# A change to a kernel

A Trainium2 kernel in Tile for eight cores. Each change is traced through the code before it is run; then its result is given, and at the end why.

## The inputs

From the reference program:

~~~python
kernel_name = 'mk_seq_preln_d1_jaxref_r4_7fe4c6'
~~~

The reference program's inputs, by name, type and shape, before any split over the cores:

~~~text
L0_attn_x: bfloat16 [2, 4096, 256]
L0_attn_ln1_g: bfloat16 [256]
L0_attn_ln1_b: bfloat16 [256]
L0_attn_wq: bfloat16 [256, 256]
L0_attn_wk: bfloat16 [256, 256]
L0_attn_wv: bfloat16 [256, 256]
L0_attn_wo: bfloat16 [256, 256]
L0_attn_ln2_g: bfloat16 [256]
L0_attn_ln2_b: bfloat16 [256]
L0_attn_w1: bfloat16 [256, 1024]
L0_attn_w2: bfloat16 [1024, 256]
L0_ffn_CB: bfloat16 [256, 256]
L0_ffn_SCB: bfloat16 [256]
L0_ffn_bias: bfloat16 [256]
~~~

## The kernel

This version passes the check below.

~~~python
import ml_dtypes
import numpy as np
from concourse import bass, mybir
from concourse.libnrt import ArmIdentity
from concourse.replica_groups import get_dma_mask_from_physical
BF = mybir.dt.bfloat16
F32 = mybir.dt.float32
I8 = mybir.dt.int8
AF = mybir.ActivationFunctionType
OP = mybir.AluOpType
ET = mybir.EngineType
EPS = 1e-5
def input_shard_spec():
    return {"L0_attn_x": ("core_a", ("core_b", "hbm"), None)}
def _target(arm, rank):
    base = arm.logical - arm.logical % 8
    for k in range(128):
        a = ArmIdentity(k, n=128)
        if a.logical == base + rank:
            return a.pa
    raise AssertionError
def _consts():
    ident = np.eye(128, dtype=np.float32)
    p = np.arange(128)
    blk = (p[:, None] // 16 == p[None, :] // 16).astype(np.float32)
    hm = np.zeros((128, 2, 16), np.float32)
    for c in range(2):
        hm[p, c, c * 8 + p // 16] = 1.0
    cen = np.concatenate([ident - 1.0 / 256.0, np.full((128, 128), -1.0 / 256.0, np.float32)], axis=1)
    row = (p[:, None] == 0) * np.ones((1, 128), np.float32)
    return np.concatenate([ident, blk, hm.reshape(128, -1), row, cen], axis=1).astype(ml_dtypes.bfloat16)
def _sel():
    sel = np.zeros((64, 4, 2, 128), np.float32)
    for t in range(4):
        for c in range(2):
            for d in range(128):
                sel[t * 16 + c * 8 + d // 16, t, c, d] = 1.0
    return sel.reshape(64, -1).astype(ml_dtypes.bfloat16)
def kernel(tc, ins, outs):
    nc = tc.nc
    x = ins["L0_attn_x"]
    out = outs[0]
    NT = 8
    CHUNKS = [(0, 1), (1, 2), (3, 2), (5, 2), (7, 1)]
    NCH = len(CHUNKS)
    table = nc.inline_tensor(_consts())
    seltab = nc.inline_tensor(_sel())
    with (
        tc.sbuf_pool(name="const", bufs=1) as cp,
        tc.sbuf_pool(name="act", bufs=1) as ap,
        tc.sbuf_pool(name="work", bufs=3) as wp,
        tc.psum_pool(name="ps", bufs=2) as pp,
    ):
        def mm_tile(shape, name, dt=F32):
            return pp.tile(shape, dt, name=name, tag="mm", bufs=3)
        def tp_tile(name):
            return pp.tile([128, 1024], BF, name=name, tag="tp", bufs=2)
        def ff_tile(shape, name):
            return pp.tile(shape, F32, name=name, tag="ff", bufs=3)
        kvmine = cp.tile([128, 132], F32, name="kvmine")
        kvall = cp.tile([128, 3, 132], F32, name="kvall")
        kvx = [kvmine[:, 0:128].bitcast(BF)] + [kvall[:, i, 0:128].bitcast(BF) for i in range(3)]
        recv = [cp.tile([128, 7, n, 256], BF, name=f"recv{i}") for i, (t0, n) in enumerate(CHUNKS)]
        xt = ap.tile([128, NT, 256], BF, name="xt")
        xv = x[0].rearrange("(p t) d -> p t d", p=128)
        cb = cp.tile([128, 672], BF, name="cbf")
        row1 = cb[:, 288:416]
        cen = cb[:, 416:672]
        sel = cp.tile([64, 1024], BF, name="sel")
        zsel = ap.tile([128, 2, 16], BF, name="zsel")
        hm = cb[:, 256:288].rearrange("p (c h) -> p c h", c=2)
        ident = cb[:, 0:128]
        blkm = cb[:, 128:256]
        vec = cp.tile([4, 128], BF, name="vec")
        vec2 = cp.tile([6, 128], BF, name="vec2")
        brow = cp.tile([128, 256], BF, name="brow")
        ones = cp.tile([128, 512], BF, name="ones")
        mhalf = cp.tile([128, 16], F32, name="mhalf")
        cst = cp.tile([128, 4], F32, name="cst")
        cols = cp.tile([128, 4], F32, name="cols")
        b1b = cp.tile([128, 2], BF, name="b1b")
        g2b = cp.tile([128, 4], F32, name="g2b")
        scbs = cp.tile([128, 2], F32, name="scbs")
        mv = ap.tile([128, NT, 2], F32, name="mv1")
        lg = ap.tile([128, NT], F32, name="lg")
        r01 = ap.tile([128, NT], F32, name="r01")
        tw = ap.tile([128, NT], F32, name="tw")
        rr = ap.tile([128, NT], F32, name="rr")
        shift = ap.tile([128, NT], F32, name="shift")
        n1 = ap.tile([128, NT, 256], BF, name="n1")
        uT = ap.tile([128, 2, 1024], BF, name="uT")
        phk = ap.tile([128, NT, 256], BF, name="phk")
        phq = ap.tile([128, 2, 1024], BF, name="phq")
        phn = ap.tile([128, 2, 1024], BF, name="phn")
        Gs = ap.tile([128, 2, 256], BF, name="Gs")
        bv = cp.tile([128, 2], F32, name="bv")
        Bm = cp.tile([128, 2, 128], BF, name="Bm")
        Qs = cp.tile([128, 2, 256], F32, name="Qs")
        cws = cp.tile([128, 2, 256], BF, name="cws")
        cm_ = cp.tile([128, 2], F32, name="cm_")
        cT = cp.tile([128, 2, 256], BF, name="cT")
        zall = ap.tile([128, 2], F32, name="zall")
        z2 = ap.tile([128, 2], F32, name="z2")
        zblk = ap.tile([128, 2, 128], BF, name="zblk")
        Ps = ap.tile([128, 2, 256], BF, name="Ps")
        def loadw(name, kc, n, eng):
            t = cp.tile([128, kc, n], BF, name="w_" + name)
            eng.dma_start(out=t[:], in_=ins[name][:].rearrange("(c p) n -> p c n", p=128))
            return t
        def loadv(v, i, name):
            nc.gpsimd.dma_start(out=v[2 * i:2 * i + 2, :], in_=ins[name][:].rearrange("(c d) -> c d", c=2))
        def stats1(c):
            stats(xt[:, 2 * c:2 * c + 2, :], mv[:, 2 * c:2 * c + 2, :], 2)
        def lnexp(c):
            s = slice(2 * c, 2 * c + 2)
            nc.scalar.activation(lg[:, s], mv[:, s, 1], AF.Ln, bias=cst[:, 0:1], scale=1.0 + EPS)
            nc.scalar.activation(r01[:, s], lg[:, s], AF.Exp, scale=-0.5)
        def norm1(c):
            for t in (2 * c, 2 * c + 1):
                nc.vector.tensor_scalar(n1[:, t, :], xt[:, t, :], mv[:, t, 0:1], r01[:, t:t + 1], op0=OP.subtract, op1=OP.mult)
        tps = {}
        kps = {}
        eks = {}
        def trans1(c):
            tp = tp_tile("tp")
            tps[c] = tp[:, 0:512].rearrange("p (h n) -> p h n", h=2)
            for i in range(2):
                for h in range(2):
                    nc.tensor.transpose(tps[c][:, h, 128 * i:128 * i + 128], n1[:, 2 * c + i, 128 * h:128 * h + 128], ident)
        def evac1(c):
            for h in range(2):
                if h == 1:
                    nc.vector.tensor_scalar(uT[:, h, 256 * c:256 * c + 256], tps[c][:, h, :], cols[:, h:h + 1], cols[:, 2 + h:3 + h], op0=OP.mult, op1=OP.add)
                else:
                    nc.scalar.activation(uT[:, h, 256 * c:256 * c + 256], tps[c][:, h, :], AF.Identity, bias=cols[:, 2 + h:3 + h], scale=cols[:, h:h + 1])
        def kmm1(c):
            kps[c] = mm_tile([128, 2, 256], "kp")
        def kmm(c):
            kp = kps[c]
            for i in range(2):
                nc.tensor.matmul(kp[:, i, :], row1, ones[:, 0:256], start=True, stop=False)
                for h in range(2):
                    nc.tensor.matmul(kp[:, i, :], uT[:, h, 256 * c + 128 * i:256 * c + 128 * i + 128], wk[:, h, :], start=False, stop=(h == 1))
        def kexp(c):
            eks[c] = wp.tile([128, 2, 256], BF, name="ek")
            nc.scalar.activation(eks[c][:], kps[c][:], AF.Exp, bias=cst[:, 2:3])
        def kphi(c):
            nc.vector.scalar_tensor_tensor(phk[:, 2 * c:2 * c + 2, :], kps[c][:], 1.0, eks[c][:], op0=OP.max, op1=OP.min)
        def gmm(c):
            for t in (2 * c, 2 * c + 1):
                for h in range(2):
                    nc.tensor.matmul(G[h][:], n1[:, t, 128 * h:128 * h + 128], phk[:, t, :], start=(t == 0), stop=(t == NT - 1))
        qps, eqs = {}, {}
        def qmm(n, m):
            qp = mm_tile([128, 512], "qp")
            qps[n, m] = qp
            nc.tensor.matmul(qp[:], row1, ones[:, 0:512], start=True, stop=False)
            for h in range(2):
                nc.tensor.matmul(qp[:], wq[:, h, 128 * m:128 * m + 128], uT[:, h, 512 * n:512 * n + 512], start=False, stop=(h == 1))
        def qexp(n, m):
            eqs[n, m] = wp.tile([128, 512], BF, name="eq")
            nc.scalar.activation(eqs[n, m][:], qps[n, m][:], AF.Exp, bias=cst[:, 2:3])
        def qphi(n, m):
            nc.vector.scalar_tensor_tensor(phq[:, m, 512 * n:512 * n + 512], qps[n, m][:], 1.0, eqs[n, m][:], op0=OP.max, op1=OP.min)
        dps, rds = {}, {}
        def warm(dst, k):
            for _ in range(k):
                nc.tensor.matmul(dst, ones[:, 0:128], ones[:, 0:dst.shape[1]], start=True, stop=True)
        def den0(k):
            t0, n = CHUNKS[k]
            dps[k] = ff_tile([128, 2, 128 * n], "dp")
            for c in range(2):
                nc.tensor.matmul(dps[k][:, c, :], zblk[:, c, :], phq[:, c, 128 * t0:128 * (t0 + n)], start=True, stop=True)
        def den0act(k):
            n = CHUNKS[k][1]
            ld = wp.tile([128, 2, 128 * n], F32, name=f"ld{n}")
            nc.scalar.activation(ld[:], dps[k][:], AF.Ln, bias=cst[:, 1:2])
            rds[k] = ap.tile([128, 2, 128 * n], BF, name=f"rd{k}")
            nc.scalar.activation(rds[k][:], ld[:], AF.Exp, scale=-1.0)
        dht, rTs = {}, {}
        def denh(j):
            dht[j] = ff_tile([128, 4, 16], "dh")
            for i in range(4):
                t = 4 * j + i
                for c in range(2):
                    nc.tensor.matmul(dht[j][:, i, :], phq[:, c, 128 * t:128 * t + 128], zsel[:, c, :], start=(c == 0), stop=(c == 1))
        def denhact(j):
            ld = wp.tile([128, 64], F32, name="ldh")
            nc.scalar.activation(ld[:], dht[j][:].rearrange("p a b -> p (a b)"), AF.Ln, bias=cst[:, 1:2])
            dht[j] = wp.tile([128, 64], BF, name="rdh")
            nc.scalar.activation(dht[j][:], ld[:], AF.Exp, scale=-1.0)
        def denht(j):
            tp = tp_tile("tph")
            nc.tensor.transpose(tp[0:64, 0:128], dht[j][:], ident)
            rTs[j] = ap.tile([64, 128], BF, name=f"rT{j}")
            nc.vector.tensor_copy(rTs[j][:], tp[0:64, 0:128])
        def denb(k):
            t0, n = CHUNKS[k]
            rds[k] = ff_tile([128, 2, 128 * n], "db")
            for c in range(2):
                for i in range(n):
                    j, u = divmod(t0 + i, 4)
                    nc.tensor.matmul(rds[k][:, c, 128 * i:128 * i + 128], sel[:, 256 * u + 128 * c:256 * u + 128 * c + 128], rTs[j][:], start=True, stop=True)
        def denmul(k):
            t0, n = CHUNKS[k]
            ts = slice(128 * t0, 128 * (t0 + n))
            nc.vector.tensor_tensor(phn[:, :, ts], phq[:, :, ts], rds[k][:], op=OP.mult)
        S = [dict() for _ in range(NCH)]
        def stats(src, dst, n):
            st = [wp.tile([128, 6], F32, name=f"st{i}") for i in range(n)]
            for i in range(n):
                nc.vector.bn_stats(st[i][:], src[:, i, :])
            for i in range(n):
                nc.vector.bn_aggr(dst[:, i, :], st[i][:])
        def rstd(mv_t, n):
            e = wp.tile([128, n], F32, name=f"e{n}")
            r = wp.tile([128, n], F32, name=f"r{n}")
            nc.gpsimd.tensor_scalar(e[:], mv_t[:, :, 1], EPS, None, op0=OP.add)
            nc.gpsimd.tensor_tensor(r[:], e[:], mhalf[:, 0:n], op=OP.pow)
            return r
        def yalloc(c):
            S[c]["yp"] = mm_tile([128, CHUNKS[c][1], 256], "yp")
        def ymm(c):
            t0, n = CHUNKS[c]
            if "yp" not in S[c]:
                yalloc(c)
            yp = S[c]["yp"]
            for i in range(n):
                t = t0 + i
                for h in range(2):
                    nc.tensor.matmul(yp[:, i, :], phn[:, h, 128 * t:128 * t + 128], Ps[:, h, :], start=(h == 0), stop=(h == 1))
        def x2i(c, i):
            t0, n = CHUNKS[c]
            if i == 0:
                S[c]["x2"] = wp.tile([128, n, 256], BF, name=f"x2_{n}")
                S[c]["m2"] = wp.tile([128, n, 2], F32, name=f"m2_{n}")
            t = t0 + i
            nc.vector.scalar_tensor_tensor(S[c]["x2"][:, i, :], xt[:, t, :], rr[:, t:t + 1], S[c]["yp"][:, i, :], op0=OP.mult, op1=OP.add)
        def x2(c):
            t0, n = CHUNKS[c]
            for i in range(n):
                x2i(c, i)
            stats(S[c]["x2"], S[c]["m2"], n)
        def rstd_act(c):
            n = CHUNKS[c][1]
            e = wp.tile([128, n], F32, name=f"e{n}")
            S[c]["r2"] = r = wp.tile([128, n], F32, name=f"r{n}")
            nc.scalar.activation(e[:], S[c]["m2"][:, :, 1], AF.Ln, bias=cst[:, 3:4])
            nc.scalar.activation(r[:], e[:], AF.Exp, scale=-0.5)
        def pool2(c):
            t0, n = CHUNKS[c]
            if "r2" not in S[c]:
                S[c]["r2"] = rstd(S[c]["m2"], n)
            S[c]["sx"] = sx = wp.tile([128, n, 256], BF, name=f"sx_{n}")
            nc.gpsimd.tensor_tensor(sx[:], S[c]["x2"][:], xt[:, t0:t0 + n, :], op=OP.add)
        def norm2(c):
            t0, n = CHUNKS[c]
            S[c]["n2"] = n2 = wp.tile([128, n, 256], BF, name=f"n2_{n}")
            for i in range(n):
                nc.vector.tensor_scalar(n2[:, i, :], S[c]["x2"][:, i, :], S[c]["m2"][:, i, 0:1], S[c]["r2"][:, i:i + 1], op0=OP.subtract, op1=OP.mult)
        def transn(c, key):
            t0, n = CHUNKS[c]
            tp = tp_tile("tpn")
            v = tp[:, 0:256 * n].rearrange("p (h n) -> p h n", h=2)
            S[c]["tp" + key] = v
            for i in range(n):
                for h in range(2):
                    nc.tensor.transpose(v[:, h, 128 * i:128 * i + 128], S[c][key][:, i, 128 * h:128 * h + 128], ident)
        def evach(c):
            t0, n = CHUNKS[c]
            S[c]["hT"] = hT = wp.tile([128, 2, 128 * n], BF, name=f"hT_{n}")
            for h in range(2):
                if c == 0:
                    nc.vector.tensor_scalar(hT[:, h, :], S[c]["tpn2"][:, h, :], g2b[:, h:h + 1], g2b[:, 2 + h:3 + h], op0=OP.mult, op1=OP.add)
                else:
                    nc.scalar.activation(hT[:, h, :], S[c]["tpn2"][:, h, :], AF.Identity, bias=g2b[:, 2 + h:3 + h], scale=g2b[:, h:h + 1])
        def groups(c):
            return 2 * CHUNKS[c][1]
        def ff1(c, g):
            t0, n = CHUNKS[c]
            per = 4 // n
            hT = S[c]["hT"]
            if ("fp", g) not in S[c]:
                S[c]["fp", g] = ff_tile([128, per, 128 * n], "fp")
            fp = S[c]["fp", g]
            for j in range(per):
                f = g * per + j
                for h in range(2):
                    nc.tensor.matmul(fp[:, j, :], w1[:, h, 128 * f:128 * f + 128], hT[:, h, :], start=(h == 0), stop=(h == 1))
        def quant(c, g):
            t0, n = CHUNKS[c]
            per = 4 // n
            if g % 2 == 0:
                S[c]["qi"] = wp.tile([128, 2 * per, 128 * n], I8, name=f"qi_{n}")
            u = g % 2
            nc.vector.tensor_scalar(S[c]["qi"][:, u * per:u * per + per, :], S[c]["fp", g][:], 127.0, -128.0, op0=OP.min, op1=OP.max)
        def gelu(c, g2):
            t0, n = CHUNKS[c]
            per = 4 // n
            if g2 == 0:
                S[c]["ge"] = wp.tile([128, 8, 128 * n], BF, name=f"ge_{n}", bufs=2)
            nc.scalar.activation(S[c]["ge"][:, 2 * g2 * per:2 * (g2 + 1) * per, :], S[c]["qi"][:], AF.Gelu_apprx_tanh, scale=0.1)
        def ff2(c):
            t0, n = CHUNKS[c]
            S[c]["x4p"] = x4p = mm_tile([128, n, 256], "x4p")
            ge = S[c]["ge"]
            for i in range(n):
                nc.tensor.matmul(x4p[:, i, :], ident, S[c]["sx"][:, i, :], start=True, stop=False)
                for f in range(8):
                    nc.tensor.matmul(x4p[:, i, :], ge[:, f, 128 * i:128 * i + 128], w2[:, f, :], start=False, stop=(f == 7))
        def evac4(c):
            t0, n = CHUNKS[c]
            S[c]["x4"] = wp.tile([128, n, 256], BF, name=f"x4_{n}")
            for i in range(n):
                nc.scalar.activation(S[c]["x4"][:, i, :], S[c]["x4p"][:, i, :], AF.Identity, bias=shift[:, t0 + i:t0 + i + 1])
        def stats4(c):
            t0, n = CHUNKS[c]
            S[c]["m3"] = m3 = wp.tile([128, n, 2], F32, name=f"m3_{n}")
            stats(S[c]["x4"], m3, n)
        def pool4(c):
            n = CHUNKS[c][1]
            S[c]["r3"] = rstd(S[c]["m3"], n)
            t0 = CHUNKS[c][0]
            S[c]["x4b"] = wp.tile([128, n, 256], F32, name=f"x4b_{n}")
            nc.gpsimd.tensor_tensor(S[c]["x4b"][:], S[c]["x4"][:], brow[:].unsqueeze(1).to_broadcast([128, n, 256]), op=OP.add)
        def evaca(c):
            t0, n = CHUNKS[c]
            S[c]["aT"] = aT = wp.tile([128, 2, 128 * n], BF, name=f"aT_{n}")
            nc.scalar.copy(aT[:], S[c]["tpx4"])
        def cbmm(c):
            t0, n = CHUNKS[c]
            S[c]["op"] = op_ = mm_tile([128, n, 256], "op_")
            for i in range(n):
                for h in range(2):
                    nc.tensor.matmul(op_[:, i, :], S[c]["aT"][:, h, 128 * i:128 * i + 128], cT[:, h, :], start=(h == 0), stop=(h == 1))
        def evaco(c):
            t0, n = CHUNKS[c]
            S[c]["ot"] = ot = wp.tile([128, n, 256], BF, name=f"ot_{n}")
            for i in range(n):
                nc.vector.scalar_tensor_tensor(ot[:, i, :], S[c]["op"][:, i, :], S[c]["r3"][:, i:i + 1], S[c]["x4b"][:, i, :], op0=OP.mult, op1=OP.add)
        ov = out[:].rearrange("b s d -> (b s) d").rearrange("(r p t) d -> p r t d", r=8, p=128)
        def send(cc, c):
            t0, n = CHUNKS[c]
            ts = slice(t0, t0 + n)
            ot = S[c]["ot"]
            for arm in tc.SwitchCoreId([ET.Pool, ET.SP], n=128):
                rank = arm.logical % 8
                if rank == 0:
                    cc.wait_inc(cc.sems[1 + c], 3 * 16 + 4 * 8, acquire=[recv[c][:]])
                    nc.sync.dma_start(out=ov[:, 1:8, ts, :], in_=recv[c][:])
                else:
                    pa = _target(arm, 0)
                    cc.remote_dma(recv[c][:, rank - 1, :, :], ot[:], remote_sem=cc.sems[1 + c], pid=pa.pnc, routing_id=pa.rid,
                                  dma_engine_mask=get_dma_mask_from_physical(arm.pa.phys, pa.phys))
        with tc.manual_schedule():
            for i in range(2):
                nc.sync.dma_start(out=xt[:, 2 * i:2 * i + 2, :], in_=xv[:, 2 * i:2 * i + 2, :])
            nc.gpsimd.dma_start(out=cb[:], in_=table[:])
            nc.scalar.preload_act_table_set("natural_log_exp_and_others")
            for i, n in enumerate(("L0_attn_ln1_g", "L0_attn_ln1_b")):
                nc.scalar.dma_start(out=vec[2 * i:2 * i + 2, :], in_=ins[n][:].rearrange("(c d) -> c d", c=2))
            wk = loadw("L0_attn_wk", 2, 256, nc.scalar)
            for i in range(2, 4):
                nc.sync.dma_start(out=xt[:, 2 * i:2 * i + 2, :], in_=xv[:, 2 * i:2 * i + 2, :])
            for i, n in enumerate(("L0_attn_ln2_g", "L0_attn_ln2_b", "L0_ffn_SCB")):
                loadv(vec2, i, n)
            nc.gpsimd.dma_start(out=brow[:], in_=ins["L0_ffn_bias"][:].unsqueeze(0).to_broadcast([128, 256]))
            wv = loadw("L0_attn_wv", 2, 256, nc.sync)
            wq = loadw("L0_attn_wq", 2, 256, nc.sync)
            wo = loadw("L0_attn_wo", 2, 256, nc.sync)
            cw = loadw("L0_ffn_CB", 2, 256, nc.sync)
            nc.sync.dma_start(out=sel[:], in_=seltab[:])
            w1 = loadw("L0_attn_w1", 2, 1024, nc.sync)
            w2 = loadw("L0_attn_w2", 8, 256, nc.sync)
            gwv = cp.tile([128, 2, 256], BF, name="gwv")
            nc.vector.memset(cst[:, 0:1], EPS * EPS)
            nc.vector.memset(cst[:, 1:2], 1e-6)
            nc.vector.memset(cst[:, 2:3], -1.0)
            nc.vector.memset(ones[:], 1.0)
            nc.vector.memset(mhalf[:], -0.5)
            wps = mm_tile([128, 512], "wps")
            for _ in range(9):
                nc.tensor.matmul(wps[:], ones[:, 0:128], ones[:], start=True, stop=True)
            nc.vector.memset(cst[:, 3:4], EPS)
            stats1(0)
            lnexp(0)
            vps = ff_tile([128, 512], "vps").bitcast(BF)
            nc.tensor.transpose(vps[:, 0:4], vec[:], ident[0:4, 0:4])
            stats1(1)
            nc.vector.tensor_copy(cols[:], vps[:, 0:4])
            norm1(0)
            lnexp(1)
            trans1(0)
            nc.vector.tensor_copy(b1b[:], cols[:, 2:4])
            stats1(2)
            evac1(0)
            for c in range(2):
                nc.gpsimd.tensor_scalar(gwv[:, c, :], wv[:, c, :], cols[:, c:c + 1], None, op0=OP.mult)
            norm1(1)
            trans1(1)
            kmm1(0)
            warm(kps[0][:, 0, :], 8)
            kmm(0)
            lnexp(2)
            stats1(3)
            evac1(1)
            kexp(0)
            norm1(2)
            trans1(2)
            kmm1(1)
            warm(kps[1][:, 0, :], 4)
            kmm(1)
            lnexp(3)
            evac1(2)
            kexp(1)
            norm1(3)
            trans1(3)
            G = [ff_tile([128, 256], "G0"), ff_tile([128, 256], "G1")]
            kphi(0)
            kmm1(2)
            kmm(2)
            evac1(3)
            gmm(0)
            kexp(2)
            kphi(1)
            kmm1(3)
            kmm(3)
            kexp(3)
            gmm(1)
            kphi(2)
            gmm(2)
            qmm(0, 0)
            kphi(3)
            gmm(3)
            zp = ff_tile([128, 2], "zp")
            for h in range(2):
                for t in range(NT):
                    nc.tensor.matmul(zp[:, h:h + 1], phk[:, t, 128 * h:128 * h + 128], ones[:, 0:1], start=(t == 0), stop=(t == NT - 1))
            nc.vector.tensor_copy(Gs[:, 0, :], G[0][:])
            nc.scalar.copy(Gs[:, 1, :], G[1][:])
            nc.vector.tensor_copy(kvmine[:, 128:130], zp[:])
            kvp = mm_tile([128, 2, 128], "kvp")
            for c in range(2):
                for h in range(2):
                    nc.tensor.matmul(kvp[:, c, :], gwv[:, h, 128 * c:128 * c + 128], Gs[:, h, 128 * c:128 * c + 128], start=(h == 0), stop=(h == 1))
            for c in range(2):
                nc.vector.tensor_tensor(kvx[0][:, 128 * c:128 * c + 128], kvp[:, c, :], blkm, op=OP.mult)
            qmm(0, 1)
            qexp(0, 0)
            qexp(0, 1)
            nc.gpsimd.tensor_scalar(tw[:], mv[:, :, 1], EPS, None, op0=OP.add)
            nc.gpsimd.tensor_tensor(rr[:], tw[:], mhalf[:, 0:NT], op=OP.pow)
        cm = tc.collective(
            replica_groups=[list(range(8))],
            shared_outs=[kvall[:]] + [t[:] for t in recv],
            sems=1 + NCH,
        )
        with cm as cc:
            for arm in tc.SwitchCoreId([ET.Pool], n=128):
                rank = arm.logical % 8
                dsts = []
                for d in (1, 2, 3):
                    pa = _target(arm, rank ^ d)
                    dsts.append(bass.Dst(kvall[:, d - 1, 0:130], rid=pa.rid, pnc=pa.pnc, write_sem=cc.sems[0].sem))
                cc.remote_dma_fused([bass.RemoteDMATransfer(dma_engine_mask=0xFFFF, srcs=[kvmine[:, 0:130]], dsts=dsts)])
            cc.wait_inc(cc.sems[0], 48, acquire=[kvall[:]])
            with tc.manual_schedule():
                qmm(1, 0)
                qexp(1, 0)
                qphi(0, 0)
                bvp = ff_tile([128, 512], "bvp")
                for m in range(2):
                    for h in range(2):
                        nc.tensor.matmul(bvp[:, m:m + 1], wv[:, h, 128 * m:128 * m + 128], b1b[:, h:h + 1], start=(h == 0), stop=(h == 1))
                vps2 = bvp.bitcast(BF)
                nc.tensor.transpose(vps2[:, 128:134], vec2[:], ident[0:6, 0:6])
                nc.vector.tensor_copy(bv[:], bvp[:, 0:2])
                nc.vector.tensor_scalar(g2b[:], vps2[:, 128:132], 10.0, None, op0=OP.mult)
                nc.vector.tensor_scalar(scbs[:], vps2[:, 132:134], 1.0 / 127.0, None, op0=OP.mult)
                for c in range(2):
                    nc.vector.tensor_scalar(Bm[:, c, :], blkm, bv[:, c:c + 1], None, op0=OP.mult)
                qphi(0, 1)
                qmm(1, 1)
                qexp(1, 1)
                Qp = ff_tile([128, 2, 256], "Qp")
                for c in range(2):
                    nc.tensor.matmul(Qp[:, c, :], Bm[:, c, :], wo[:, c, :], start=True, stop=True)
                nc.scalar.copy(Qs[:], Qp[:])
                for c in range(2):
                    nc.gpsimd.tensor_scalar(cws[:, c, :], cw[:, c, :], scbs[:, c:c + 1], None, op0=OP.mult)
                nc.vector.tensor_reduce(z2[:], kvall[:, :, 128:130].rearrange("p r c -> p c r"), op=OP.add, axis=mybir.AxisListType.X)
                nc.vector.tensor_tensor(zall[:], kvmine[:, 128:130], z2[:], op=OP.add)
                for c in range(2):
                    nc.vector.tensor_scalar(zblk[:, c, :], blkm, zall[:, c:c + 1], None, op0=OP.mult)
                for c in range(2):
                    nc.vector.tensor_scalar(zsel[:, c, :], hm[:, c, :], zall[:, c:c + 1], None, op0=OP.mult)
                Pp = [ff_tile([128, 256], f"Pp{c}") for c in range(2)]
                def pmm(c):
                    for r in range(4):
                        nc.tensor.matmul(Pp[c][:], kvx[r][:, 128 * c:128 * c + 128], wo[:, c, :], start=(r == 0), stop=(r == 3))
                pmm(0)
                den0(0)
                den0act(0)
                pmm(1)
                den0(1)
                den0act(1)
                denh(0)
                denhact(0)
                for c in range(2):
                    nc.vector.scalar_tensor_tensor(Ps[:, c, :], Qs[:, c, :], zall[:, c:c + 1], Pp[c][:], op0=OP.mult, op1=OP.add)
                denmul(0)
                yalloc(0)
                warm(S[0]["yp"][:, 0, :], 3)
                ymm(0)
                qphi(1, 0)
                x2(0)
                denmul(1)
                rstd_act(0)
                pool2(0)
                yalloc(1)
                warm(S[1]["yp"][:, 0, :], 6)
                ymm(1)
                qphi(1, 1)
                denh(1)
                denhact(1)
                nc.scalar.preload_act_table_set("gelu_apprx_tanh_and_others")
                norm2(0)
                transn(0, "n2")
                x2i(1, 0)
                evach(0)
                x2i(1, 1)
                ff1(0, 0)
                ff1(0, 1)
                denht(0)
                denht(1)
                quant(0, 0)
                stats(S[1]["x2"], S[1]["m2"], 2)
                pool2(1)
                quant(0, 1)
                gelu(0, 0)
                nc.vector.scalar_tensor_tensor(shift[:], mv[:, :, 0], -1.0, rr[:], op0=OP.mult, op1=OP.mult)
                denb(2)
                denmul(2)
                norm2(1)
                transn(1, "n2")
                evach(1)
                denb(3)
                denmul(3)
                denb(4)
                denmul(4)
            for c in range(1, NCH + 2):
                a, b, d = c + 1, c - 1, c - 2
                A, M, B, D = a < NCH, c < NCH, 0 <= b < NCH, 0 <= d < NCH
                with tc.manual_schedule():
                    if A:
                        ymm(a)
                        x2(a)
                        pool2(a)
                    half = groups(c) // 2 if M else 0
                    if M:
                        for g in range(half):
                            ff1(c, g)
                        for g in range(half):
                            quant(c, g)
                            if g % 2:
                                gelu(c, g // 2)
                    if D:
                        cbmm(d)
                        evaco(d)
                        nc.scalar.dma_start(out=ov[:, 0, CHUNKS[d][0]:CHUNKS[d][0] + CHUNKS[d][1], :], in_=S[d]["ot"][:])
                    if A:
                        norm2(a)
                    if c == 1:
                        cps = tp_tile("cps")[:, 0:512].rearrange("p (h n) -> p h n", h=2)
                        for h in range(2):
                            for k in range(2):
                                nc.tensor.transpose(cps[:, h, 128 * k:128 * k + 128], cws[:, k, 128 * h:128 * h + 128], ident)
                        cTr = cp.tile([128, 2, 256], BF, name="cTr")
                        nc.scalar.copy(cTr[:], cps)
                    if B:
                        ff2(b)
                        evac4(b)
                    if A:
                        transn(a, "n2")
                    if c == 1:
                        cTp = mm_tile([128, 2, 256], "cTp")
                        for h in range(2):
                            nc.tensor.matmul(cTp[:, h, :], cen[:, 0:128], cTr[:, h, :], start=True, stop=False)
                            nc.tensor.matmul(cTp[:, h, :], cen[:, 128:256], cTr[:, 1 - h, :], start=False, stop=True)
                        nc.scalar.copy(cT[:], cTp[:])
                    if B:
                        stats4(b)
                        pool4(b)
                    if A:
                        evach(a)
                    if M:
                        for g in range(half, groups(c)):
                            ff1(c, g)
                    if B:
                        transn(b, "x4")
                        evaca(b)
                    if M:
                        for g in range(half, groups(c)):
                            quant(c, g)
                            if g % 2:
                                gelu(c, g // 2)
                if D:
                    send(cc, d)
~~~

## The check

Each version is built for the chip and then run in the instruction-level simulator with its race detector on. The run must end, and the outputs must be finite and agree with the reference within bounds. A version can fail by a data race, a semaphore race, a deadlock, NaN or inf, wrong values, a read of memory that it has not written, or a refusal by the build. The simulator fills memory that was never written with NaN and refuses most reads of bytes that still belong to an earlier tile. Tile gives a tile its slot at its first write; tiles of one tag take their slots in the order in which the code first writes them, while other ready work may be reordered; a deadlock over slots is found when the kernel is built.

## Change 1, to the kernel above

~~~diff
--- before.py
+++ after.py
@@ -102,6 +102,7 @@
         zall = ap.tile([128, 2], F32, name="zall")
         z2 = ap.tile([128, 2], F32, name="z2")
         zblk = ap.tile([128, 2, 128], BF, name="zblk")
+        zmb = ap.tile([128, 2, 128], BF, name="zmb")
         Ps = ap.tile([128, 2, 256], BF, name="Ps")
         def loadw(name, kc, n, eng):
             t = cp.tile([128, kc, n], BF, name="w_" + name)
@@ -133,14 +134,15 @@
                     nc.vector.tensor_scalar(uT[:, h, 256 * c:256 * c + 256], tps[c][:, h, :], cols[:, h:h + 1], cols[:, 2 + h:3 + h], op0=OP.mult, op1=OP.add)
                 else:
                     nc.scalar.activation(uT[:, h, 256 * c:256 * c + 256], tps[c][:, h, :], AF.Identity, bias=cols[:, 2 + h:3 + h], scale=cols[:, h:h + 1])
-        def kmm1(c):
+        def kmm1(c, w):
             kps[c] = mm_tile([128, 2, 256], "kp")
+            warm(kps[c][:, 0, :], w)
+            nc.tensor.matmul(kps[c][:].rearrange("p a b -> p (a b)"), row1, ones[:], start=True, stop=False)
         def kmm(c):
             kp = kps[c]
             for i in range(2):
-                nc.tensor.matmul(kp[:, i, :], row1, ones[:, 0:256], start=True, stop=False)
-                for h in range(2):
-                    nc.tensor.matmul(kp[:, i, :], uT[:, h, 256 * c + 128 * i:256 * c + 128 * i + 128], wk[:, h, :], start=False, stop=(h == 1))
+                for h in range(2):
+                    nc.tensor.matmul(kp[:, i, :], uT[:, h, 256 * c + 128 * i:256 * c + 128 * i + 128], wk[:, h, :], start=False, stop=(i == 1 and h == 1))
         def kexp(c):
             eks[c] = wp.tile([128, 2, 256], BF, name="ek")
             nc.scalar.activation(eks[c][:], kps[c][:], AF.Exp, bias=cst[:, 2:3])
@@ -355,11 +357,11 @@
         with tc.manual_schedule():
             for i in range(2):
                 nc.sync.dma_start(out=xt[:, 2 * i:2 * i + 2, :], in_=xv[:, 2 * i:2 * i + 2, :])
-            nc.gpsimd.dma_start(out=cb[:], in_=table[:])
-            nc.scalar.preload_act_table_set("natural_log_exp_and_others")
             for i, n in enumerate(("L0_attn_ln1_g", "L0_attn_ln1_b")):
                 nc.scalar.dma_start(out=vec[2 * i:2 * i + 2, :], in_=ins[n][:].rearrange("(c d) -> c d", c=2))
-            wk = loadw("L0_attn_wk", 2, 256, nc.scalar)
+            nc.scalar.preload_act_table_set("natural_log_exp_and_others")
+            nc.sync.dma_start(out=cb[:], in_=table[:])
+            wk = loadw("L0_attn_wk", 2, 256, nc.gpsimd)
             for i in range(2, 4):
                 nc.sync.dma_start(out=xt[:, 2 * i:2 * i + 2, :], in_=xv[:, 2 * i:2 * i + 2, :])
             for i, n in enumerate(("L0_attn_ln2_g", "L0_attn_ln2_b", "L0_ffn_SCB")):
@@ -369,7 +371,6 @@
             wq = loadw("L0_attn_wq", 2, 256, nc.sync)
             wo = loadw("L0_attn_wo", 2, 256, nc.sync)
             cw = loadw("L0_ffn_CB", 2, 256, nc.sync)
-            nc.sync.dma_start(out=sel[:], in_=seltab[:])
             w1 = loadw("L0_attn_w1", 2, 1024, nc.sync)
             w2 = loadw("L0_attn_w2", 8, 256, nc.sync)
             gwv = cp.tile([128, 2, 256], BF, name="gwv")
@@ -379,7 +380,7 @@
             nc.vector.memset(ones[:], 1.0)
             nc.vector.memset(mhalf[:], -0.5)
             wps = mm_tile([128, 512], "wps")
-            for _ in range(9):
+            for _ in range(8):
                 nc.tensor.matmul(wps[:], ones[:, 0:128], ones[:], start=True, stop=True)
             nc.vector.memset(cst[:, 3:4], EPS)
             stats1(0)
@@ -387,67 +388,65 @@
             vps = ff_tile([128, 512], "vps").bitcast(BF)
             nc.tensor.transpose(vps[:, 0:4], vec[:], ident[0:4, 0:4])
             stats1(1)
+            norm1(0)
             nc.vector.tensor_copy(cols[:], vps[:, 0:4])
-            norm1(0)
             lnexp(1)
             trans1(0)
-            nc.vector.tensor_copy(b1b[:], cols[:, 2:4])
+            kmm1(0, 6)
             stats1(2)
             evac1(0)
+            nc.gpsimd.tensor_copy(b1b[:], cols[:, 2:4])
             for c in range(2):
                 nc.gpsimd.tensor_scalar(gwv[:, c, :], wv[:, c, :], cols[:, c:c + 1], None, op0=OP.mult)
+            lnexp(2)
             norm1(1)
+            kmm(0)
             trans1(1)
-            kmm1(0)
-            warm(kps[0][:, 0, :], 8)
-            kmm(0)
-            lnexp(2)
+            kexp(0)
             stats1(3)
             evac1(1)
-            kexp(0)
+            lnexp(3)
+            kmm1(1, 4)
+            kmm(1)
             norm1(2)
             trans1(2)
-            kmm1(1)
-            warm(kps[1][:, 0, :], 4)
-            kmm(1)
-            lnexp(3)
-            evac1(2)
             kexp(1)
             norm1(3)
             trans1(3)
-            G = [ff_tile([128, 256], "G0"), ff_tile([128, 256], "G1")]
+            evac1(2)
             kphi(0)
-            kmm1(2)
+            kmm1(2, 0)
             kmm(2)
             evac1(3)
+            kexp(2)
+            G = [ff_tile([128, 256], "G0"), ff_tile([128, 256], "G1")]
             gmm(0)
-            kexp(2)
             kphi(1)
-            kmm1(3)
+            kmm1(3, 0)
             kmm(3)
             kexp(3)
             gmm(1)
             kphi(2)
+            zp = ff_tile([128, 2], "zp")
+            def zmm(t0, t1):
+                for t in range(t0, t1):
+                    for h in range(2):
+                        nc.tensor.matmul(zp[:, h:h + 1], phk[:, t, 128 * h:128 * h + 128], ones[:, 0:1], start=(t == 0 and h == 0), stop=(t == NT - 1 and h == 1))
             gmm(2)
-            qmm(0, 0)
+            zmm(0, 6)
             kphi(3)
             gmm(3)
-            zp = ff_tile([128, 2], "zp")
-            for h in range(2):
-                for t in range(NT):
-                    nc.tensor.matmul(zp[:, h:h + 1], phk[:, t, 128 * h:128 * h + 128], ones[:, 0:1], start=(t == 0), stop=(t == NT - 1))
+            zmm(6, 8)
             nc.vector.tensor_copy(Gs[:, 0, :], G[0][:])
             nc.scalar.copy(Gs[:, 1, :], G[1][:])
             nc.vector.tensor_copy(kvmine[:, 128:130], zp[:])
             kvp = mm_tile([128, 2, 128], "kvp")
+            warm(kvp[:, 0, :], 3)
             for c in range(2):
                 for h in range(2):
                     nc.tensor.matmul(kvp[:, c, :], gwv[:, h, 128 * c:128 * c + 128], Gs[:, h, 128 * c:128 * c + 128], start=(h == 0), stop=(h == 1))
             for c in range(2):
                 nc.vector.tensor_tensor(kvx[0][:, 128 * c:128 * c + 128], kvp[:, c, :], blkm, op=OP.mult)
-            qmm(0, 1)
-            qexp(0, 0)
-            qexp(0, 1)
             nc.gpsimd.tensor_scalar(tw[:], mv[:, :, 1], EPS, None, op0=OP.add)
             nc.gpsimd.tensor_tensor(rr[:], tw[:], mhalf[:, 0:NT], op=OP.pow)
         cm = tc.collective(
@@ -465,35 +464,39 @@
                 cc.remote_dma_fused([bass.RemoteDMATransfer(dma_engine_mask=0xFFFF, srcs=[kvmine[:, 0:130]], dsts=dsts)])
             cc.wait_inc(cc.sems[0], 48, acquire=[kvall[:]])
             with tc.manual_schedule():
-                qmm(1, 0)
-                qexp(1, 0)
-                qphi(0, 0)
+                qmm(0, 0)
+                qexp(0, 0)
+                qmm(0, 1)
+                qexp(0, 1)
                 bvp = ff_tile([128, 512], "bvp")
                 for m in range(2):
                     for h in range(2):
                         nc.tensor.matmul(bvp[:, m:m + 1], wv[:, h, 128 * m:128 * m + 128], b1b[:, h:h + 1], start=(h == 0), stop=(h == 1))
                 vps2 = bvp.bitcast(BF)
                 nc.tensor.transpose(vps2[:, 128:134], vec2[:], ident[0:6, 0:6])
+                for c in range(2):
+                    nc.vector.tensor_scalar(zmb[:, c, :], blkm, kvmine[:, 128 + c:129 + c], None, op0=OP.mult)
                 nc.vector.tensor_copy(bv[:], bvp[:, 0:2])
+                for c in range(2):
+                    nc.vector.tensor_scalar(Bm[:, c, :], blkm, bv[:, c:c + 1], None, op0=OP.mult)
+                qphi(0, 0)
+                Qp = ff_tile([128, 2, 256], "Qp")
+                for c in range(2):
+                    nc.tensor.matmul(Qp[:, c, :], Bm[:, c, :], wo[:, c, :], start=True, stop=True)
+                qmm(1, 0)
+                nc.scalar.copy(Qs[:], Qp[:])
+                qexp(1, 0)
+                qphi(0, 1)
                 nc.vector.tensor_scalar(g2b[:], vps2[:, 128:132], 10.0, None, op0=OP.mult)
                 nc.vector.tensor_scalar(scbs[:], vps2[:, 132:134], 1.0 / 127.0, None, op0=OP.mult)
                 for c in range(2):
-                    nc.vector.tensor_scalar(Bm[:, c, :], blkm, bv[:, c:c + 1], None, op0=OP.mult)
-                qphi(0, 1)
+                    nc.gpsimd.tensor_scalar(cws[:, c, :], cw[:, c, :], scbs[:, c:c + 1], None, op0=OP.mult)
                 qmm(1, 1)
                 qexp(1, 1)
-                Qp = ff_tile([128, 2, 256], "Qp")
+                nc.vector.tensor_reduce(z2[:], kvall[:, :, 128:130].rearrange("p r c -> p c r"), op=OP.add, axis=mybir.AxisListType.X)
                 for c in range(2):
-                    nc.tensor.matmul(Qp[:, c, :], Bm[:, c, :], wo[:, c, :], start=True, stop=True)
-                nc.scalar.copy(Qs[:], Qp[:])
-                for c in range(2):
-                    nc.gpsimd.tensor_scalar(cws[:, c, :], cw[:, c, :], scbs[:, c:c + 1], None, op0=OP.mult)
-                nc.vector.tensor_reduce(z2[:], kvall[:, :, 128:130].rearrange("p r c -> p c r"), op=OP.add, axis=mybir.AxisListType.X)
+                    nc.vector.scalar_tensor_tensor(zblk[:, c, :], blkm, z2[:, c:c + 1], zmb[:, c, :], op0=OP.mult, op1=OP.add)
                 nc.vector.tensor_tensor(zall[:], kvmine[:, 128:130], z2[:], op=OP.add)
-                for c in range(2):
-                    nc.vector.tensor_scalar(zblk[:, c, :], blkm, zall[:, c:c + 1], None, op0=OP.mult)
-                for c in range(2):
-                    nc.vector.tensor_scalar(zsel[:, c, :], hm[:, c, :], zall[:, c:c + 1], None, op0=OP.mult)
                 Pp = [ff_tile([128, 256], f"Pp{c}") for c in range(2)]
                 def pmm(c):
                     for r in range(4):
@@ -504,49 +507,46 @@
                 pmm(1)
                 den0(1)
                 den0act(1)
-                denh(0)
-                denhact(0)
                 for c in range(2):
                     nc.vector.scalar_tensor_tensor(Ps[:, c, :], Qs[:, c, :], zall[:, c:c + 1], Pp[c][:], op0=OP.mult, op1=OP.add)
                 denmul(0)
                 yalloc(0)
-                warm(S[0]["yp"][:, 0, :], 3)
+                warm(S[0]["yp"][:, 0, :], 2)
                 ymm(0)
-                qphi(1, 0)
+                den0(2)
                 x2(0)
-                denmul(1)
                 rstd_act(0)
                 pool2(0)
+                qphi(1, 0)
+                denmul(1)
+                den0act(2)
                 yalloc(1)
-                warm(S[1]["yp"][:, 0, :], 6)
+                warm(S[1]["yp"][:, 0, :], 2)
                 ymm(1)
-                qphi(1, 1)
-                denh(1)
-                denhact(1)
-                nc.scalar.preload_act_table_set("gelu_apprx_tanh_and_others")
                 norm2(0)
                 transn(0, "n2")
+                qphi(1, 1)
+                evach(0)
                 x2i(1, 0)
-                evach(0)
-                x2i(1, 1)
                 ff1(0, 0)
                 ff1(0, 1)
-                denht(0)
-                denht(1)
+                den0(3)
+                den0act(3)
+                den0(4)
+                den0act(4)
+                nc.scalar.preload_act_table_set("gelu_apprx_tanh_and_others")
+                x2i(1, 1)
                 quant(0, 0)
                 stats(S[1]["x2"], S[1]["m2"], 2)
                 pool2(1)
                 quant(0, 1)
                 gelu(0, 0)
                 nc.vector.scalar_tensor_tensor(shift[:], mv[:, :, 0], -1.0, rr[:], op0=OP.mult, op1=OP.mult)
-                denb(2)
                 denmul(2)
                 norm2(1)
                 transn(1, "n2")
                 evach(1)
-                denb(3)
                 denmul(3)
-                denb(4)
                 denmul(4)
             for c in range(1, NCH + 2):
                 a, b, d = c + 1, c - 1, c - 2
~~~

### Trace

1. The diff, in order.
 - New tile `zmb`, [128, 2, 128] BF, 512 bytes per partition.
 - `kmm1(c, w)` now allocates `kp`, warms it, and issues one 512-column bias matmul. `kmm` keeps only the accumulating matmuls.
 - `cb` moves to the sync queue, `wk` to gpsimd, the table preload follows the `vec` loads, and the `sel` load goes.
 - Warm-up count falls from 9 to 8.
 - The first block is reordered: `cols`, `b1b` (now on gpsimd), `lnexp`, `kmm1`, `evac1`, `G`, `zp` via `zmm`, a warm on `kvp`. The `qmm`/`qexp` calls of half 0 leave.
 - The collective block: `qmm(0, *)` arrives, `zmb` is written, `zblk` is formed from `z2` and `zmb`, `zsel` goes.
 - The tail: `denh`, `denht`, `denb` calls go; `den0(2)`, `den0(3)`, `den0(4)` and their `den0act` arrive; `qphi(1, 0)`, `qphi(1, 1)`, `denmul(1)` move.

2. Does one bias matmul with one `start` serve both halves of `kp`? The tile [128, 2, 256] F32 is 2048 bytes, one bank. The bias matmul writes all 512 columns with `start=True`, so it clears the bank's bits and sets all of them. The four `start=False` matmuls of `kmm` then add, i=0 on columns 0..255 and i=1 on 256..511. The warm writes with `start=True` come before the bias matmul on the same engine and are overwritten by it. The Trainium skill's PSUM page gives these semantics, and matmuls complete in program order. The sums are as before.

3. `zmm`: does column 1 start correctly with only `t == 0 and h == 0` starting? That first matmul clears the bits of the whole bank on the quadrants it writes and sets column 0's. The h=1, t=0 matmul finds column 1's bit clear and overwrites; trips t=1..7 add. Calls cover 0..5 and 6..7, and kphi(3) precedes the second call, kphi(2) the first. Column sums are complete at t=7.

4. Slots of tag "mm", 3 of them: wps 0, kp0 1, kp1 2, kp2 0, kp3 1, kvp 2, qp00 0, qp01 1, qp10 2, qp11 0, yp0 1, yp1 1. Could a PE wait depend on a later PE instruction? kp3 waits for `kphi(0)`, placed before `kmm1(3, 0)`; kvp for `kphi(1)`; qp11 for `qphi(0, 0)`; yp0 for `qphi(0, 1)`; yp1 for `x2(0)`, which precedes `yalloc(1)`. Each release has its producers earlier in PE text, so no cycle.

5. Tag "tp", 2 slots: trans1(2) waits for evac1(0), trans1(3) for evac1(1). Both evacuations are issued before. evac1(2) now follows trans1(3), on other engines, and needs only trans1(2). Closed.

6. Tag "ff", 3 slots: vps 0, G0 1, G1 2, zp 0, bvp 1, Qp 2, Pp0 0, dp0 1, Pp1 2, dp1 0, dp2 1. dp1 waits for the c=0 trip of the `Ps` write, a Vector instruction that depends on Pp0, Qs and zall, not on dp1. dp2 waits for `den0act(0)`, whose operand dp0 is earlier. No cycle up to there.

7. New operands. `nc.gpsimd.tensor_copy(b1b[:], cols[:, 2:4])` is SBUF to SBUF; GpSimd touches no PSUM here. `zmb` is written by both c trips from `kvmine[:, 128 + c:129 + c]`, copied from `zp` in the first block. `zblk` = blkm·z2 + zmb, with zmb written earlier on the Vector engine; this equals blkm·(z2 + kvmine). `cb` on sync is a plain BF load. `cols` is written before evac1(0) and gwv.

8. Removed loads: does anything still read `sel`, `zsel` or `rTs`? Their readers are `denb` and `denh`, neither of which is called now. No read remains.

9. The extra `den0` calls: which `phq` columns do they read, and are these written by then? `den0(k)` reads `phq[:, c, 128 * t0:128 * (t0 + n)]` for c=0 and 1. `CHUNKS` gives (0,1), (1,2), (3,2), (5,2), (7,1).
 - k=0: columns 0..127.
 - k=1: 128..383.
 - k=2: 384..639.
 - k=3: 640..895.
 - k=4: 896..1023.
`qphi(n, m)` writes `phq[:, m, 512 * n:512 * n + 512]`, so columns 512..1023 belong to `qphi(1, 0)` for m=0 and `qphi(1, 1)` for m=1.

10. The text order in the tail is `ymm(0)`, `den0(2)`, `x2(0)`, `rstd_act(0)`, `pool2(0)`, `qphi(1, 0)`, ..., `norm2(0)`, `transn(0, "n2")`, `qphi(1, 1)`. At `den0(2)` only `qphi(0, 0)` and `qphi(0, 1)` have been traced. Columns 384..511 (t=3) are written; columns 512..639 (t=4) are written by nothing earlier, in either c. Could another name have filled them? `phq` is a bufs=1 tile with a single writer function, `qphi`; no memset touches it. The old code used `denh(0)` here, which read only t=0..3 and stayed within 0..511.

11. Might the dependency tracking still put `qphi(1, 0)` first? Dependencies follow program order: the read comes first, so the later write is held behind it as a write after read. `den0(2)` therefore reads the never-written columns on every schedule, which the simulator holds as NaN. If no check stopped it, `den0act(2)` would then carry NaN through Ln and Exp into `rds[2]`, then `phn` and the output.

12. `den0(3)` and `den0(4)` follow `qphi(1, 1)`, and `denmul(1)` needs only columns 128..383, so those are sound.

13. Weighing: the bank sharing, slot order and operand checks close. The fault of steps 9 to 11 is certain on any schedule: a matmul reads 128 columns of `phq` before their first write. It should be met as a read of unwritten memory; a report of the NaN is the main alternative.

Verdict before the run: it reads memory that it has not written, or goes out of bounds (chance of passing: 3 in 100).

### Result

The version read memory that it had not written, or went out of bounds.

~~~text
concourse.bass_interp.WorkerFailure: Worker process crashed during simulation: 1 (exit code 1), 2 (exit code 1), 3 (exit code 1), 4 (exit code 1)
Worker 1 raised RuntimeError: Attempt to read data for sbuf tensor phq_138 (id: 34) accessed memory that's partially uninitialized
(The other workers' errors are in this exception's `raised`, and on stderr.)
~~~

## Trying a fix

Steps 9 to 11 found it. Worker 1's message calls `phq_138` (id: 34) partially uninitialized: `den0(2)`, traced after `ymm(0)`, reads columns 384..639 for both c, while 512..639 come only from `qphi(1, 0)` and `qphi(1, 1)`. Its matmuls and `den0act(2)` must follow both writes.

~~~diff
--- before.py
+++ after.py
@@ -514,5 +514,4 @@
                 warm(S[0]["yp"][:, 0, :], 2)
                 ymm(0)
-                den0(2)
                 x2(0)
                 rstd_act(0)
@@ -520,5 +519,4 @@
                 qphi(1, 0)
                 denmul(1)
-                den0act(2)
                 yalloc(1)
                 warm(S[1]["yp"][:, 0, :], 2)
@@ -527,4 +525,6 @@
                 transn(0, "n2")
                 qphi(1, 1)
+                den0(2)
+                den0act(2)
                 evach(0)
                 x2i(1, 0)
~~~

Both writers of columns 512..639 now precede `den0(2)`, and the calls for chunks 3 and 4 already followed them. The first writes of tag "ff" keep their order, dp2 before the fp tiles. dp4 waits for `quant(0, 0)`, whose own inputs come earlier on TensorE, so no cycle appears. `denmul(2)` still follows `den0act(2)`. What remains is a fault later in the run, or rounding of the `rd` tiles to BF; both look small. Chance of passing: 87 in 100.

The patched version passed the check.

The pass confirms that the reordered calls met no unwritten bytes, no deadlock over slots and no values out of bounds; the patched version was not run on a chip. The patch cures the fault. It gives up issuing `den0(2)` between `ymm(0)` and `x2(0)`. By the code, a place beside `den0(3)` would also do (not run). The forecast's "dp4 waits for `quant(0, 0)`" holds only if slots go in strict turn: dp4 may instead take dp3's slot, whose reader is `den0act(3)`.

## Why change 1 failed

A matmul's read needs an earlier write of every byte it takes, and Tile orders conflicting accesses by program order, so it cannot bring a later write of them forward. The starting kernel called `den0` only for chunks 0 and 1; chunks 2 to 4 went through `denh`, with `denh(1)` after `qphi(1, 1)`. A chip would be harmed, by the code (not run): the matmul takes leftover SBUF bytes, so `rds[2]`, `phn` and the output are wrong for t = 4.

The trace in hindsight. Steps 9 to 11 decided it. The column ranges recount correctly, as do the "mm" and "tp" slots. The "ff" numbers hold only if slots are handed out in strict turn: the last reader of dp0 is `den0act(0)`, traced before `den0(1)`, so dp1 may take dp0's slot and need not wait for `Ps`. No cycle arises either way.

Step 10 has one false aside: "The old code used `denh(0)` here". The old `denh(0)` stood straight after `den0act(1)`, ahead of the `Ps` writes; between `ymm(0)` and `x2(0)` the old code had `qphi(1, 0)`. The finding does not rest on it. In step 7, "this equals" holds only up to rounding: `zmb` is a BF tile, so the `kvmine` term is rounded before the sum, which the old `zall` form did not do.

The patched version keeps the shared `kp` start, `zmm`, the `zblk` form and the dropped `sel`, so its pass settles those doubts for the simulator. No second fault showed.

To carry over. When a per-chunk reader is extended to more chunks, compute the column range of each new call and check that the write which gives each byte of that range its value is traced before it, above all for a chunk that straddles two writers' ranges.
